# A change to a kernel

A Trainium2 kernel in raw Bass for eight cores. Each change is traced through the code before it is run; then its result is given, and at the end why.

## The inputs

The reference program's inputs, by name, type and shape, before any split over the cores:

~~~text
L0_attn_hidden_states: float32 [8, 2048, 1024]
L0_attn_Wq: float32 [256, 1024]
L0_attn_Wk: float32 [256, 1024]
L0_attn_Wv: float32 [1024, 1024]
L0_attn_Wo: float32 [1024, 1024]
L0_attn_g_weight: float32 [64]
L0_ffn_W1: float32 [4096, 1024]
L0_ffn_b1: float32 [4096]
L0_ffn_W2: float32 [1024, 4096]
L0_ffn_b2: float32 [1024]
~~~

## The kernel

This version passes the check below. Parts that the changes do not touch are left out, as marked.

~~~python
import contextlib
import math
import numpy as np
import concourse.bass as bass
import concourse.mybir as mybir
from concourse.bass_utils import run_bass_kernel_spmd
F32 = mybir.dt.float32
BF16 = mybir.dt.bfloat16
AF = mybir.ActivationFunctionType
ALU = mybir.AluOpType
AX = mybir.AxisListType.X
T = 2048
D = 1024
E = 64
FF = 4096
NT = 16
KD = 8
NI = 32
NJ = 32
SC = 1.0 / math.sqrt(32.0)
BI = 4.0 / math.sqrt(32.0)
KB = 1024
SBUF_BASE = 16512
EMPTIED_BY = {"q": "D", "k": "D", "qk": "D", "qg": "A", "qv": "A", "s": "A",
              "vk": "A", "v": "A", "kx": "A", "q2": "A", "vv": "A", "v1": "A", "t": "A",
              "wo": "D", "th": "D"}
TH_SLOT = 26
TH2_J = 20
def ln_tiles(i):
    if i == 0:
        return (5,)
    if i == 1:
        return (6, 7)
    return (i + 6,) if i <= 9 else ()
def turned_first(i):
    return (i + 4,) if i in (1, 2) else (i + 5,) if 3 <= i <= 10 else ()
def turned_late(i):
    return {0: (4,), 2: (7,)}.get(i, ())
def own_unit(n):
    if 16 <= n < 28:
        return ("kx", n)
    return ("v", n) if n % 16 == 15 else ("vk", n)
def side_unit(i):
    B, ph = i // 4, i % 4
    if i < 16:
        base = 16 + 4 * (B - 1)
        if ph == 2:
            return ("qk", B + 1)
        if ph == 3:
            return ("qv" if B else "qg", B + 1)
        if B:
            return (("vv", base), ("v1", base + 2))[ph]
    elif B < 7 and ph in (1, 2):
        return (("qk", "qg")[ph - 1], B + 1)
    return None
def side_value(B):
    return 16 + 4 * (B - 2) + 3
def value_unit(n):
    if not 16 <= n < 28:
        return own_unit(n)
    m, r = divmod(n - 16, 4)
    return (("vv", n), ("vv", n - 1), ("v1", n), ("qv", m + 2))[r]
def square_unit(B):
    return ("qv" if 2 <= B <= 4 else "qg", B)
N_FIRST = 18
N_SETUP = 27
def unit_table():
    order = [("q", 0), ("k", 0), ("qg", 0)]
    for i in range(NI):
        order += [("s", i)]
        if i == 0:
            order += [("vk", 0)]
        order += [("t", t) for t in turned_first(i)]
        if i + 1 < NI:
            order += [own_unit(i + 1)]
            if (i + 1) % 16:
                order += [("q2", i + 1)]
        order += [("t", t) for t in turned_late(i)]
        if i >= 19:
            order += [("wo", i - 3)]
        if side_unit(i) is not None:
            order += [side_unit(i)]
        if i == TH_SLOT:
            order += [("th", 0)]
    return order + [("wo", 29), ("wo", 30), ("wo", 31)]
UNITS = unit_table()
UID = {u: n for n, u in enumerate(UNITS)}
A_DONE = []
D_DONE = []
# ... lines 90 to 92 left out
PAIR_NO = [(n - UID[("s", 31)]) % 2 for n in range(len(UNITS))]
# ... lines 94 to 97 left out
LAST_ON_PAIR = [max([m for m in range(n) if PAIR_NO[m] == PAIR_NO[n]], default=None)
                for n in range(len(UNITS))]
LOADS = [("a1", n) for n in range(16)] + [("t1", n) for n in range(13)]
LOADS += [("t2", 0), ("t1", 13), ("t2", 1), ("t1", 14), ("t2", 2), ("t1", 15)]
LOADS += [("t2", n) for n in range(3, 16)]
LID = {x: n for n, x in enumerate(LOADS)}
STG = [n % 2 for n in range(len(LOADS))]
STG[LID[("t2", 14)]] = 1
STG[LID[("t2", 15)]] = 1
ORD = [STG[:n + 1].count(STG[n]) for n in range(len(LOADS))]
Q_BEFORE = {("a1", 2): 3, ("a1", 6): 4, ("a1", 9): 5, ("a1", 13): 6, ("t1", 1): 7}
T_PE = 4
A1_DVE = list(range(10, 16))
A1_ACT = list(range(16, 26))
def updates(i):
    return i + 1 if i < 15 else i
def pair_of(g):
    if g < 4:
        return ("SS", "ST", "ST", "W")[g]
    return ("SS", "ST", "W", "Y")[g % 4]
def build_program():
    nc = bass.Bass("TRN2", target_bir_lowering=False)
    x_d = nc.dram_tensor("x", [T, D], F32, kind="ExternalInput").ap()
    wqk_d = nc.dram_tensor("wqk", [2, 128, KD, 256], F32, kind="ExternalInput").ap()
    wv_d = nc.dram_tensor("wv", [2, KD, 128, 512], F32, kind="ExternalInput").ap()
    wo_d = nc.dram_tensor("wo", [KD, 2, 128, 512], F32, kind="ExternalInput").ap()
    g_d = nc.dram_tensor("g128", [128, 1], F32, kind="ExternalInput").ap()
    w1_d = nc.dram_tensor("w1r", [16, 4, 128, 512], F32, kind="ExternalInput").ap()
    b1_d = nc.dram_tensor("b1r", [128, 32], F32, kind="ExternalInput").ap()
    w2_d = nc.dram_tensor("w2r", [16, 4, 128, 512], F32, kind="ExternalInput").ap()
    b2_d = nc.dram_tensor("b2r", [1, D], F32, kind="ExternalInput").ap()
    out_d = nc.dram_tensor("out", [T, D], F32, kind="ExternalOutput").ap()
    res_scr = nc.dram_tensor("res_scr", [T, D], F32, kind="Internal").ap()
    def at(name, shape, dt, off_kb):
        return nc.alloc_sbuf_tensor_at(name, shape, dt,
                                       offset=SBUF_BASE + int(off_kb * KB))
# ... lines 134 to 152 left out
    wv = at("wv_sb", [128, 2, KD, 512], BF16, 84)
    xr = at("xr", [128, 4, D], F32, 60)
    xn_tm = at("xn_tm", [128, 2, D], BF16, 200)
    ident = at("ident", [128, 128], BF16, 196.25)
    hio = at("hio", [128, 8], F32, 48.25)
    htmp = at("htmp", [128, 8], F32, 48.5)
    hmask = at("hmask", [128, 8], F32, 48.75)
    wo = at("wo_sb", [128, KD, D], BF16, 100)
    yT = at("yT", [128, NT, KD, 128], BF16, 116)
    qblk = at("qblk", [128, 2, 8, 512], BF16, 148)
    qkT = at("qkT", [128, 2, 2, 512], BF16, 164)
    vk = at("vk", [128, 2, 1024], BF16, 168)
    v2 = at("v2", [128, 12, 512], BF16, 48)
# ... lines 166 to 168 left out
    Am = at("Am", [128, 2, 8, 128], BF16, 181)
    qf1 = at("qf1", [128, 2, 2, 512], BF16, 185)
    st0 = at("st0", [128, 512], BF16, 189)
    st1 = at("st1", [128, 2, 256], BF16, 190)
    ysq = at("ysq", [128, 512], BF16, 191)
    ytm = at("ytm", [128, 2, 512], BF16, 192)
    L0 = at("L0", [128, 8, 8, 16], BF16, 194)
    L1 = at("L1", [128, 8, 8], BF16, 196)
    KX = at("KX", [128, 8, 64], BF16, 196.5)
    tril = at("tril", [128, 128], BF16, 197.5)
    tril05 = at("tril05", [128, 128], BF16, 197.75)
    tio = at("tio", [128, 8, 16], F32, 198)
    Ix = at("Ix", [128, 8, 25], BF16, 198.5)
    Bh = at("Bh", [128, 8], F32, 199)
    mio = at("mio", [128, 2, 4], F32, 199.25)
    mtmp = at("mtmp", [128, 4], F32, 199.5)
    m1 = at("m1", [128, 2, 4], F32, 199.75)
    C_G, C_EPS, C_BI, C_Z, C_O, C_J = 0, 1, 2, 3, 4, 12
    C_S1, C_S2, C_TH, C_T1, C_T1N, C_T2, C_T2N = 5, 6, 7, 8, 9, 10, 11
    C_A1, C_A2 = 16, 32
    C_B1 = 48
    C_ST = 80
    C_MV = 104
    C_SD = 108
    C_RC = 110
    C_SS = 112
    C_SR = 128
    C_RI = 144
    C_ONES = 256
    def cc(col, n=1):
        return consts[:, col:col + n]
    nc.const_aps.register(F32, 0.0, cc(C_Z))
    nc.const_aps.register(F32, 1.0, cc(C_O))
    pSS = nc.alloc_psum_tensor("pSS", [128, 1024], F32)
    pST = nc.alloc_psum_tensor("pST", [128, 1024], F32)
    pY = nc.alloc_psum_tensor("pY", [128, 1024], F32)
    pW = nc.alloc_psum_tensor("pW", [128, 1024], F32)
    PAIR = {"SS": pSS, "ST": pST, "Y": pY, "W": pW}
    def out_bank(n):
        t = (pSS, pSS, pST, pST, pW, pW, pY, pY)[n % 8]
        return t[:, 512 * (n % 2):512 * (n % 2) + 512]
    def bank(key, half=0):
        t = (pSS, pW, pY)[PAIR_NO[UID[key]]]
        return t[:, 512 * half:512 * half + 512]
    def banks(key):
        return (pSS, pW, pY)[PAIR_NO[UID[key]]][:]
    ctx = contextlib.ExitStack()
    def S(name):
        return ctx.enter_context(nc.semaphore(name))
    class Ring:
        def __init__(self, name, k):
            self.s = [S(f"{name}{n}") for n in range(k)]
        def inc(self, dma, i):
            dma.then_inc(self.s[i % len(self.s)], 16)
        def wait_done(self, e, i):
            e.wait_ge(self.s[i % len(self.s)], 16 * (i // len(self.s) + 1))
    dC = S("dC"); dB2 = S("dB2"); dX = Ring("dX", 4); dA2 = Ring("dA2", 2)
    dQK = [S("dQK0"), S("dQK1")]; dV0 = [S("dV0a"), S("dV0b")]; dV1 = [S("dV1a"), S("dV1b")]; dWO = S("dWO")
    dQS = S("dQS"); dQP = S("dQP"); dQR = S("dQR"); dYT = Ring("dYT", 2); dXS = Ring("dXS", 2)
    dRS = Ring("dRS", 2); dRL = Ring("dRL", 2); dO = Ring("dO", 2)
    dL = [S("dL0"), S("dL1")]
    sIO = S("sIO"); sMS = S("sMS"); sSU = S("sSU")
    sLB = S("sLB"); sLA = S("sLA"); sLS = S("sLS"); sLR = S("sLR"); sXN = S("sXN")
    pWU = S("pWU"); pYD = S("pYD"); pU = S("pU"); pH = S("pH")
    pTH = S("pTH"); pO = S("pO"); pT = S("pT")
    aT = S("aT"); aW = S("aW"); aYS = S("aYS"); aRS = S("aRS"); aS0 = S("aS0")
    sA1 = S("sA1"); sA1D = S("sA1D"); sA2 = S("sA2"); aG = S("aG")
    dQM = S("dQM"); dMK = S("dMK"); dW = S("dW"); dKF = S("dKF"); dRD = S("dRD"); dRC = S("dRC")
    dNM = S("dNM"); dS1 = S("dS1"); sTR = S("sTR"); sTH = S("sTH"); sTC = S("sTC")
    sWOG = S("sWOG"); sT1 = S("sT1"); sT2 = S("sT2"); sTA = S("sTA")
    dRB = S("dRB"); dRX = S("dRX"); dOE = S("dOE")
    def load_done(e, key):
        n = LID[key]
        e.wait_ge(dL[STG[n]], 16 * ORD[n])
    def unit_filled(e, key):
        e.wait_ge(pWU, UID[key] + 1)
    def unit_emptied(e, key):
        if EMPTIED_BY[key[0]] == "A":
            e.wait_ge(aW, A_DONE[UID[key]])
        else:
            e.wait_ge(dW, D_DONE[UID[key]])
    def bank_free(e, key):
        m = LAST_ON_PAIR[UID[key]]
        if m is not None:
            unit_emptied(e, UNITS[m])
    def q_ready(e, B):
        unit_emptied(e, ("qk" if B else "q", B))
    def k_ready(e, B):
        unit_emptied(e, ("qk" if B else "k", B))
    TURN = (pW, pSS, pST, pY)
    def turned(e, t):
        if t < T_PE:
            e.wait_ge(aT, t + 1)
        else:
            unit_emptied(e, ("t", t))
    def values(n):
        return v2[:, n - 16, :] if 16 <= n < 28 else vk[:, n % 2, 0:512]
    def q_block(e, B, heads, done):
        q_ready(e, B)
        for h in heads:
            e.dma_start(out=qblk[16 * h:16 * h + 16, B % 2, h, :],
                        in_=qkT[16 * h:16 * h + 16, B % 2, 0, :]).then_inc(done, 16)
    def sync_stream(e):
        def x_in(t):
            dX.inc(e.dma_start(out=xr[:, t % 4, :],
                               in_=x_d[t * 128:(t + 1) * 128, :]), t)
        def x_next(t):
            e.wait_ge(sXN, t + 1)
            if t == 0:
                e.wait_ge(dQK[0], 16)
            elif t <= 2:
                e.wait_ge(dV0[t - 1], 16)
            if t + 4 < NT:
                x_in(t + 4)
        for t in range(4):
            x_in(t)
        e.dma_start(out=cc(C_G), in_=g_d).then_inc(dC, 16)
        e.dma_start(out=consts[:, C_B1:C_B1 + 32], in_=b1_d).then_inc(dC, 16)
        def q_raw(B):
            q_ready(e, B)
            for g in range(2):
                e.dma_start(out=qf1[64:128, B % 2, g, :],
                            in_=qkT[64 * g:64 * g + 64, B % 2, 0, :]).then_inc(dQR, 16)
        def y_out(i):
            e.wait_ge(dNM, i + 1)
            if i >= 2:
                dYT.wait_done(e, i - 2)
            dYT.inc(e.dma_start(
                out=yT[:, i % 16, 4 * (i // 16):4 * (i // 16) + 4, :],
                in_=ytm[:, i % 2, :].rearrange("p (b i) -> p b i", b=4, i=128),
                transpose=True), i)
        def res_out(c):
            unit_emptied(e, ("wo", 16 + c))
            dRS.inc(e.dma_start(out=res_scr[c * 128:(c + 1) * 128, :],
                                in_=rst[:, c % 2, :]), c)
        for t in range(3):
            x_next(t)
        e.wait_ge(sMS, 4)
        q_raw(0)
        for t in (3, 4):
            x_next(t)
        for i in range(NI):
            if i >= 1:
                y_out(i - 1)
            for t in ln_tiles(i):
                x_next(t)
            if side_unit(i) is not None and side_unit(i)[0] == "qk":
                q_block(e, i // 4 + 1, range(4), dQS)
                q_raw(i // 4 + 1)
            if i >= 19:
                res_out(i - 19)
        y_out(31)
        dYT.wait_done(e, 31)
        for n in range(16):
            if n < 3:
# ... lines 324 to 341 left out
        def final_out(n):
            t, dh = (n % 16), n // 16
            e.wait_ge(dOE, n + 1)
            dO.inc(e.dma_start(out=out_d[t * 128:(t + 1) * 128,
                                         dh * 512:(dh + 1) * 512],
                               in_=osb[:, n % 2, :]), n)
# ... lines 348 to 359 left out
    def gp_stream(e):
        e.iota(tio[:].rearrange("p a b -> p (a b)"), [[1, 128]], base=0,
               channel_multiplier=-1,
               allow_small_or_imprecise_dtypes=True).then_inc(sIO, 1)
        e.iota(hio[:], [[-16, 8]], base=0, channel_multiplier=1,
               allow_small_or_imprecise_dtypes=True).then_inc(sIO, 1)
        e.iota(mio[:, 0, :], [[-8, 4]], base=0, channel_multiplier=1,
               allow_small_or_imprecise_dtypes=True).then_inc(sIO, 1)
        e.iota(mio[:, 1, :], [[-16, 4]], base=-64, channel_multiplier=1,
               allow_small_or_imprecise_dtypes=True).then_inc(sIO, 1)
        e.wait_ge(sSU, N_FIRST)
        e.memset(m1[:], 0.0).then_inc(sMS, 1)
        e.memset(kf1[:].rearrange("p a g t -> p (a g t)"), 1.0).then_inc(sMS, 1)
        e.memset(qf1[:].rearrange("p a g t -> p (a g t)"), 1.0).then_inc(sMS, 1)
        e.memset(qblk[:, 1, :, :].rearrange("p h t -> p (h t)").bitcast(F32),
                 0.0).then_inc(sMS, 1)
        for t in range(3):
            dX.wait_done(e, t)
        e.dma_start(out=wqk[:, 0, :, :], in_=wqk_d[0]).then_inc(dQK[0], 16)
        dX.wait_done(e, 3)
        for n in range(2):
            e.dma_start(out=wv[:, 0, 4 * n:4 * n + 4, :],
                        in_=wv_d[0, 4 * n:4 * n + 4].rearrange("k p f -> p k f")
                        ).then_inc(dV0[n], 16)
        def slot(i):
            e.wait_ge(dMK, i + 1)
        for n in range(2):
            slot(n)
            e.dma_start(out=wv[:, 1, 4 * n:4 * n + 4, :],
                        in_=wv_d[1, 4 * n:4 * n + 4].rearrange("k p f -> p k f")
                        ).then_inc(dV1[n], 16)
        q_block(e, 1, range(4, 8), dQP)
        for n, i in enumerate((3, 4, 5, 7)):
            if i == 7:
                q_block(e, 2, range(4, 8), dQP)
            slot(i)
            e.dma_start(
                out=wo[:, 2 * n:2 * n + 2, :].rearrange("p k (h f) -> p (k h) f",
                                                        h=2, f=512),
                in_=wo_d[2 * n:2 * n + 2].rearrange("k h p f -> p (k h) f")
            ).then_inc(dWO, 16)
        slot(8)
        e.dma_start(out=wqk[:, 1, :, :], in_=wqk_d[1]).then_inc(dQK[1], 16)
        e.dma_start(out=b2bc[:], in_=b2_d.broadcast_to([128, D])).then_inc(dB2, 16)
        for n, (kind, u) in enumerate(LOADS):
            if (kind, u) in Q_BEFORE:
                q_block(e, Q_BEFORE[(kind, u)], range(4, 8), dQP)
            before = [m for m in range(n) if STG[m] == STG[n]]
            if before:
                was, wu = LOADS[before[-1]]
                if was == "a1" and wu < len(A1_DVE):
                    e.wait_ge(sA1D, wu + 1)
                elif was == "a1":
                    e.wait_ge(sA1, wu + 1 - len(A1_DVE))
                else:
                    e.wait_ge({"t1": sT1, "t2": sT2}[was], wu + 1)
            src = w1_d[u] if kind in ("a1", "t1") else w2_d[u]
            e.dma_start(out=stg[:, STG[n], :].rearrange("p (m f) -> p m f", m=4, f=512),
                        in_=src.rearrange("m p f -> p m f")).then_inc(dL[STG[n]], 16)
    def vec_stream(e):
        su = [0]
        def pub(ins):
            su[0] += 1
            ins.then_inc(sSU, 1)
        def fence():
            e.wait_ge(sSU, su[0])
        def ln_a(t):
            dX.wait_done(e, t)
            s6 = C_ST + 12 * (t % 2)
            e.bn_stats(cc(s6, 6), xr[:, t % 4, 0:512]).then_inc(sLB, 1)
            e.bn_stats(cc(s6 + 6, 6), xr[:, t % 4, 512:1024]).then_inc(sLB, 1)
            e.wait_ge(sLB, 2 * t + 2)
            e.bn_aggr(cc(C_MV + 2 * (t % 2), 2), cc(s6, 12)).then_inc(sLA, 1)
        def ln_b(t):
            e.wait_ge(sLS, t + 1)
            e.reciprocal(cc(C_RC + t % 2), cc(C_SD + t % 2)).then_inc(sLR, 1)
            if t >= T_PE + 2:
                unit_filled(e, ("t", t - 2))
            elif t >= 2:
                e.wait_ge(pT, t - 1)
            e.wait_ge(sLR, t + 1)
            e.tensor_scalar(xn_tm[:, t % 2, :], xr[:, t % 4, :],
                            cc(C_MV + 2 * (t % 2)), cc(C_RC + t % 2),
                            ALU.subtract, ALU.mult).then_inc(sXN, 1)
        pub(e.memset(cc(C_EPS), 1e-5))
        pub(e.memset(cc(C_BI), BI))
# ... lines 446 to 457 left out
        pub(e.scalar_tensor_tensor(hmask[:], hio[:], 15.0, htmp[:], ALU.is_le,
                                   ALU.mult))
        pub(e.tensor_reduce(Bh[:], Ix[:, :, 0:16], AX, ALU.add))
        pub(e.tensor_copy(L0[:, :, 0, :], Ix[:, :, 0:16]))
        ixw = Ix[:, :, 1:17]
        window = bass.AP(ixw.tensor, ixw.offset,
                         [list(ixw.ap[0]), [25, 8], [1, 7], [1, 16]])
        pub(e.tensor_tensor(L0[:, :, 1:8, :],
                            Ix[:, :, 0:16].unsqueeze(2).broadcast_to([128, 8, 7, 16]),
                            window, ALU.add))
        pub(e.tensor_tensor(L1[:], Ix[:, :, 0:8], Ix[:, :, 8:16], ALU.add))
        pub(e.tensor_copy(KX[:, :, 0:24], Ix[:, :, 0:24]))
        pub(e.tensor_copy(KX[:, :, 24:48], Ix[:, :, 1:25]))
        fence()
        pub(e.scalar_tensor_tensor(KX[:, :, 48:64], Ix[:, :, 0:16], 2.0,
                                   Bh[:].unsqueeze(2).broadcast_to([128, 8, 16]),
                                   ALU.mult, ALU.subtract))
        assert su[0] == N_FIRST
        ln_a(0)
        ln_a(1)
        ln_b(0)
        ln_a(2)
        ln_b(1)
        ln_a(3)
        ln_b(2)
        ln_b(3)
        e.wait_ge(sIO, 4)
        e.wait_ge(sMS, 1)
        pub(e.tensor_scalar(mtmp[0:32], mio[0:32, 0, :], 0.0, 1.0 / 32, ALU.is_ge,
                            ALU.mult))
        pub(e.tensor_scalar(mtmp[32:64], mio[32:64, 0, :], 32.0, 1.0 / 32, ALU.is_ge,
                            ALU.mult))
        pub(e.tensor_scalar(mtmp[64:128], mio[64:128, 1, :], 0.0, 0.25, ALU.is_ge,
                            ALU.mult))
        fence()
        pub(e.scalar_tensor_tensor(m1[0:32, 0, :], mio[0:32, 0, :], 7.0, mtmp[0:32],
                                   ALU.is_le, ALU.mult))
        pub(e.scalar_tensor_tensor(m1[32:64, 1, :], mio[32:64, 0, :], 39.0,
                                   mtmp[32:64], ALU.is_le, ALU.mult))
        pub(e.scalar_tensor_tensor(
            m1[64:128, :, :], mio[64:128, 1, :].unsqueeze(1).broadcast_to([64, 2, 4]),
            15.0, mtmp[64:128].unsqueeze(1).broadcast_to([64, 2, 4]), ALU.is_le,
            ALU.mult))
        pub(e.memset(m1[32:33, 0, :], 1.0))
        pub(e.memset(m1[0:1, 1, :], 1.0))
        pub(e.tensor_scalar(tril05[:], t2, 0.0, 0.5, ALU.is_ge, ALU.mult))
        assert su[0] == N_SETUP
        def empty_first(kind, half):
            unit_filled(e, (kind, 0))
            e.tensor_copy(qkT[:, 0, half, :], bank((kind, 0))).then_inc(dW, 1)
        def empty_qk(B):
            unit_filled(e, ("qk", B))
            e.tensor_copy(qkT[:, B % 2, :, :].rearrange("p a t -> p (a t)"),
                          banks(("qk", B))).then_inc(dW, 1)
        def features_k(i):
            b = i % 2
            unit_emptied(e, own_unit(i))
            kx = vk[:, b, 512:1024].rearrange("p (h f) -> p h f", h=8, f=64)
            k16 = kx[:, :, 0:16]
            p0 = list(k16.ap[0])
            e.tensor_tensor(kf0[:, b, :, 0, :], k16, kx[:, :, 48:64], ALU.mult)
            e.tensor_tensor(
                kf0[:, b, :, 2:8:2, :],
                bass.AP(k16.tensor, k16.offset, [p0, [64, 8], [0, 3], [1, 16]]),
                bass.AP(k16.tensor, k16.offset + 2, [p0, [64, 8], [2, 3], [1, 16]]),
                ALU.mult)
            e.tensor_tensor(
                kf0[:, b, :, 1:8:2, :],
                bass.AP(k16.tensor, k16.offset, [p0, [64, 8], [0, 4], [1, 16]]),
                bass.AP(k16.tensor, k16.offset + 24, [p0, [64, 8], [2, 4], [1, 16]]),
                ALU.mult)
            o1 = kf1[:, b, :, :]
            q1 = list(o1.ap[0])
            e.tensor_tensor(
                bass.AP(o1.tensor, o1.offset, [q1, [160, 2], [8, 4], [1, 8]]),
                bass.AP(k16.tensor, k16.offset, [p0, [256, 2], [64, 4], [1, 8]]),
                bass.AP(k16.tensor, k16.offset + 8, [p0, [256, 2], [64, 4], [1, 8]]),
                ALU.mult)
            e.tensor_copy(
                bass.AP(o1.tensor, o1.offset + 64, [q1, [128, 2], [16, 4], [1, 16]]),
                bass.AP(k16.tensor, k16.offset, [p0, [256, 2], [64, 4], [1, 16]])
            ).then_inc(dKF, 1)
        def rms_and_scale(i):
            b = i % 2
            e.wait_ge(aRS, i + 1)
            ri = cc(C_RI + 8 * b, 8)
            e.reciprocal(ri, cc(C_SR + 8 * b, 8)).then_inc(dRC, 1)
            if i >= 2:
                dYT.wait_done(e, i - 2)
            e.wait_ge(dRC, i + 1)
            e.tensor_tensor(
                ytm[:, b, :].rearrange("p (h f) -> p h f", h=8, f=E),
                pY[:, 512 * b:512 * b + 512].rearrange("p (h f) -> p h f", h=8, f=E),
                ri.unsqueeze(2).broadcast_to([128, 8, E]), ALU.mult).then_inc(dNM, 1)
        def empty_wo(i):
            c = i - 16
            unit_filled(e, ("wo", i))
            if c >= 2:
                dRS.wait_done(e, c - 2)
            e.tensor_copy(rst[:, c % 2, :], banks(("wo", i))).then_inc(dW, 1)
        def abs_sum(key, col):
            load_done(e, key)
            e.tensor_reduce(cc(col), stg[:, STG[LID[key]], :], AX, ALU.add,
                            apply_absolute_value=True).then_inc(sA1D, 1)
        def abs_sum2(n):
            dA2.wait_done(e, n)
            e.tensor_reduce(cc(C_A2 + n), stg2[:, n % 2, :], AX, ALU.add,
                            apply_absolute_value=True).then_inc(sA2, 1)
        def threshold(src, n, col):
            e.tensor_scalar(cc(C_TH), src, 1.0 / (FF * D), 1e-8, ALU.mult,
                            ALU.max).then_inc(sTH, 1)
            e.wait_ge(sTH, n + 1)
            e.tensor_scalar(cc(col), cc(C_TH), 0.5, None, ALU.mult).then_inc(sTC, 1)
            e.tensor_scalar(cc(col + 1), cc(C_TH), -0.5, None,
                            ALU.mult).then_inc(sTC, 1)
            e.wait_ge(sTC, 2 * n + 2)
        tern = [0]
        def ternary(dst, key, col, done, part=slice(0, 2048)):
            load_done(e, key)
            src = stg[:, STG[LID[key]], part]
            dst = dst[:, part]
            e.tensor_single_scalar(dst, src, cc(col + 1), ALU.is_lt).then_inc(sTA, 1)
            tern[0] += 1
            e.wait_ge(sTA, tern[0])
            last = e.scalar_tensor_tensor(dst, src, cc(col), dst, ALU.is_gt,
                                          ALU.subtract)
            if part.stop == 2048:
                last.then_inc(done, 1)
        def ternary1(u, part=slice(0, 2048)):
            if u >= 3:
                e.wait_ge(pH, 4 * (u - 2))
            s = (2 * u) % 6
            ternary(w1t[:, s:s + 2, :, :].rearrange("p s k f -> p (s k f)"),
                    ("t1", u), C_T1, sT1, part)
        def ternary2(u):
            if u == 0:
                for c in (14, 15):
                    dRS.wait_done(e, c)
            if u >= 4:
                e.wait_ge(pH, {4: 56, 5: 60}.get(u, 64))
            if u >= 14:
                e.wait_ge(pO, 16)
            ternary(w2t[u][:].rearrange("p j f -> p (j f)"), ("t2", u), C_T2, sT2)
        empty_first("q", 0)
        q_ready(e, 0)
        for h in range(8):
            e.tensor_scalar(qblk[:, 0, h, :], qkT[:, 0, 0, :], hmask[:, h:h + 1], None,
                            ALU.mult).then_inc(dQM, 1)
        empty_first("k", 1)
        ln_a(4)
        e.wait_ge(sMS, 2)
        for i in range(NI):
            B = i // 4
            b = i % 2
            unit_emptied(e, ("s", i))
            e.tensor_tensor(Am[:, b, :, :], Am[:, b, :, :],
                            tril[:].unsqueeze(1).broadcast_to([128, 8, 128]),
                            ALU.mult).then_inc(dMK, 1)
            if i == 0:
                ln_b(4)
# ... lines 618 to 626 left out
            if i % 16 < 15:
                e.wait_ge(pU, updates(i))
                e.tensor_tensor(
                    st1[:].rearrange("p g (j f) -> p g j f", j=4, f=E),
                    pST[:, 512:1024].rearrange("p (g j f) -> p g j f", g=2, j=4, f=E),
                    m1[:].unsqueeze(3).broadcast_to([128, 2, 4, E]),
                    ALU.mult).then_inc(dS1, 1)
            if i >= 19:
                empty_wo(i - 3)
            if side_unit(i) is not None and side_unit(i)[0] == "qk":
                empty_qk(B + 1)
            if i in A1_DVE:
                n = A1_DVE.index(i)
                abs_sum(("a1", n), C_A1 + n)
            e.wait_ge(aYS, i + 1)
            e.tensor_reduce(cc(C_SS + 8 * b, 8),
                            ysq[:].rearrange("p (h f) -> p h f", h=8, f=E),
                            AX, ALU.add).then_inc(dRD, 1)
            for t in ln_tiles(i)[1:]:
                ln_a(t)
                ln_b(t)
            if i in (16, 17):
                e.wait_ge(dWO, 64)
                e.wait_ge(dC, 32)
                for k in range(4 * (i - 16), 4 * (i - 16) + 4):
                    e.tensor_scalar(wo[:, k, :], wo[:, k, :], cc(C_G), None,
                                    ALU.mult).then_inc(sWOG, 1)
            if i == TH_SLOT - 1:
                e.wait_ge(sA1, len(A1_ACT))
                e.wait_ge(sA1D, len(A1_DVE))
                e.tensor_reduce(cc(C_S1), cc(C_A1, 16), AX, ALU.add).then_inc(sTR, 1)
            if i == TH_SLOT:
                unit_filled(e, ("th", 0))
                e.tensor_copy(cc(C_S1), bank(("th", 0))[:, 0:1]).then_inc(dW, 1)
                unit_emptied(e, ("th", 0))
                threshold(cc(C_S1), 0, C_T1)
# ... lines 663 to 675 left out
        e.wait_ge(sA2, 16)
        e.tensor_reduce(cc(C_S2), cc(C_A2, 16), AX, ALU.add).then_inc(sTR, 1)
        e.wait_ge(pTH, 1)
        threshold(PAIR[pair_of(2 * TH2_J)][:, 0:1], 1, C_T2)
# ... lines 680 to 689 left out
        for n in range(32):
# ... lines 691 to 695 left out
            e.tensor_tensor(res[:, n % 2, :], res[:, n % 2, :],
                            b2bc[:, dh * 512:dh * 512 + 512], ALU.add).then_inc(dRB, 1)
            dXS.wait_done(e, n)
            e.wait_ge(dRB, n + 1)
            e.tensor_tensor(res[:, n % 2, :], res[:, n % 2, :], xs[:, n % 2, :],
                            ALU.add).then_inc(dRX, 1)
            e.wait_ge(pO, n + 1)
            if n >= 2:
                dO.wait_done(e, n - 2)
            e.wait_ge(dRX, n + 1)
            e.tensor_tensor(osb[:, n % 2, :], out_bank(n), res[:, n % 2, :],
                            ALU.add).then_inc(dOE, 1)
    def sca_stream(e):
        e.wait_ge(sSU, 4)
        e.activation(cc(C_J), cc(C_Z), AF.Sqrt)
        def ln_sqrt(t):
            e.wait_ge(sLA, t + 1)
            e.activation(cc(C_SD + t % 2), cc(C_MV + 2 * (t % 2) + 1), AF.Sqrt,
                         bias=cc(C_EPS)).then_inc(sLS, 1)
        def empty_own(n):
            key = own_unit(n)
            unit_filled(e, key)
            if key[0] == "vk":
                ins = e.copy(vk[:, n % 2, :], banks(key))
            elif key[0] == "v":
                ins = e.copy(vk[:, n % 2, 0:512], bank(key))
            else:
                ins = e.copy(vk[:, n % 2, 512:1024], bank(key))
            ins.then_inc(aW, 1)
        def empty_turned(t):
            unit_filled(e, ("t", t))
            e.copy(xnT[:, t, :, :].rearrange("p k f -> p (k f)"),
                   banks(("t", t))).then_inc(aW, 1)
        def features_q(n):
            unit_filled(e, ("q2", n))
            e.activation(qf0[:, n % 2, :, :].rearrange("p h f -> p (h f)"),
                         banks(("q2", n)), AF.Square).then_inc(aW, 1)
        def empty_side(key):
            kind, n = key
            unit_filled(e, key)
            if kind == "vv":
                ins = e.copy(v2[:, n - 16:n - 14, :].rearrange("p c f -> p (c f)"),
                             banks(key))
            elif kind == "v1":
                ins = e.copy(v2[:, n - 16, :], bank(key))
            else:
                e.activation(qf1[0:32, n % 2, 0, :], bank(key)[0:32, :], AF.Square)
                ins = e.activation(qf1[32:64, n % 2, 1, :], bank(key)[32:64, :],
                                   AF.Square)
                if kind == "qv":
                    ins = e.copy(values(side_value(n)), bank(key, 1))
            ins.then_inc(aW, 1)
        def rms_sqrt(i):
            e.wait_ge(dRD, i + 1)
            e.activation(cc(C_SR + 8 * (i % 2), 8), cc(C_SS + 8 * (i % 2), 8), AF.Sqrt,
                         scale=1.0 / E, bias=cc(C_EPS)).then_inc(aRS, 1)
        def abs_sum(key, col, done):
            load_done(e, key)
            buf = stg[:, STG[LID[key]], :]
            e.activation(buf, buf, AF.Abs, accum_out=cc(col)).then_inc(done, 1)
        def turn_out(t):
            e.wait_ge(pT, t + 1)
            e.copy(xnT[:, t, :, :].rearrange("p k f -> p (k f)"),
                   TURN[t][:]).then_inc(aT, 1)
# ... lines 760 to 763 left out
        turn_out(3)
        e.wait_ge(sMS, 3)
        empty_side(("qg", 0))
        for i in range(NI):
# ... lines 768 to 794 left out
            e.activation(ysq[:], pY[:, 512 * b:512 * b + 512],
                         AF.Square).then_inc(aYS, 1)
            if side_unit(i) is not None and side_unit(i)[0] != "qk":
                empty_side(side_unit(i))
# ... lines 799 to 808 left out
    def ten_stream(e):
        def proj_q_or_k(dst, B, o):
            hf, t0 = B // 4, 4 * (B % 4)
            for kd in range(KD):
                mm = e.matmul(dst, wqk[:, hf, kd, o:o + 128],
                              xnT[:, t0:t0 + 4, kd, :],
                              start=(kd == 0), stop=(kd == KD - 1))
            return mm
        def proj_v(dst, n):
            hf, c = n // 16, n % 16
            for sem in (dV0, dV1)[hf]:
                e.wait_ge(sem, 16)
            turned(e, c)
            for kd in range(KD):
                mm = e.matmul(dst, xnT[:, c, kd, :], wv[:, hf, kd, :],
                              start=(kd == 0), stop=(kd == KD - 1))
            return mm
        def own(n):
            key = own_unit(n)
            B, c4 = n // 4, n % 4
            bank_free(e, key)
            if key[0] != "kx":
                mm = proj_v(bank(key), n)
            if key[0] != "v":
                k_ready(e, B)
                mm = e.matmul(bank(key, 1 if key[0] == "vk" else 0),
                              qkT[:, B % 2, 1, 128 * c4:128 * c4 + 128],
                              KX[:].rearrange("p h f -> p (h f)"),
                              start=True, stop=True)
            mm.then_inc(pWU, 1)
        def spread_q(n):
            key = ("q2", n)
            B, c4 = n // 4, n % 4
            bank_free(e, key)
            q_ready(e, B)
            for h in range(8):
                mm = e.matmul(banks(key)[:, 128 * h:128 * h + 128],
                              L0[:, h, :, :].rearrange("p o i -> p (o i)"),
                              qkT[:, B % 2, 0, 128 * c4:128 * c4 + 128],
                              start=True, stop=True)
            mm.then_inc(pWU, 1)
        def turn(dst, t):
            e.wait_ge(sXN, t + 1)
            for kd in range(KD):
                mm = e.matmul(dst[:, 128 * kd:128 * kd + 128],
                              xn_tm[:, t % 2, 128 * kd:128 * kd + 128], ident[:],
                              start=True, stop=True)
            return mm
        def turn_unit(t):
            bank_free(e, ("t", t))
            turn(banks(("t", t)), t).then_inc(pWU, 1)
        def first(kind, o):
            key = (kind, 0)
            if kind == "q":
                e.wait_ge(dQK[0], 16)
                for t in range(4):
                    turned(e, t)
            proj_q_or_k(bank(key), 0, o).then_inc(pWU, 1)
        def side(key):
            kind, n = key
            bank_free(e, key)
            if kind == "qk":
# ... lines 871 to 874 left out
                proj_q_or_k(bank(key, 0), n, 0)
                mm = proj_q_or_k(bank(key, 1), n, 128)
            elif kind == "vv":
                proj_v(bank(key, 0), n)
                mm = proj_v(bank(key, 1), n + 1)
            elif kind == "v1":
                mm = proj_v(bank(key), n)
            else:
                q_ready(e, n)
                mm = e.matmul(bank(key)[0:64, :], L1[:].rearrange("p h i -> p (h i)"),
                              qkT[:, n % 2, 0, :], start=True, stop=True)
                if kind == "qv":
                    mm = proj_v(bank(key, 1), side_value(n))
            mm.then_inc(pWU, 1)
        def scores(i):
            B, c4 = i // 4, i % 4
            key = ("s", i)
            bank_free(e, key)
            if c4 == 0:
                if B == 0:
                    e.wait_ge(dQM, 8)
                else:
                    e.wait_ge(dQS, 64 * B)
                    e.wait_ge(dQP, 64 * B)
                k_ready(e, B)
            for n in range(2):
                mm = e.matmul(bank(key, n),
                              qkT[:, B % 2, 1, 128 * c4:128 * c4 + 128],
                              qblk[:, B % 2, 4 * n:4 * n + 4,
                                   128 * c4:128 * c4 + 128],
                              start=True, stop=True)
            mm.then_inc(pWU, 1)
        def y_before(i):
            b, B, c4 = i % 2, i // 4, i % 4
            yb = pY[:, 512 * b:512 * b + 512]
            if i >= 2:
                e.wait_ge(dNM, i - 1)
            unit_emptied(e, value_unit(i))
            e.matmul(yb, tril05[:], values(i), start=True, stop=False,
                     skip_group_check=True)
            if i % 16 == 0:
                return
            unit_emptied(e, ("q2", i))
            if c4 == 0 or i % 16 == 1:
                unit_emptied(e, square_unit(B))
                e.wait_ge(dQR, 32 * (B + 1))
            e.wait_ge(aS0, updates(i - 1))
            e.wait_ge(dS1, updates(i - 1))
            for g in range(2):
                e.matmul(yb[:, 256 * g:256 * g + 256],
                         qf1[:, B % 2, g, 128 * c4:128 * c4 + 128],
                         st1[:, g, :], start=False, stop=False,
                         skip_group_check=True)
            for h in range(8):
                e.matmul(yb[:, E * h:E * h + E], qf0[:, b, h, :],
                         st0[:, E * h:E * h + E], start=False, stop=False,
                         skip_group_check=True)
        def y_within(i):
            b = i % 2
            yb = pY[:, 512 * b:512 * b + 512]
            e.wait_ge(dMK, i + 1)
            for h in range(8):
                mm = e.matmul(yb[:, E * h:E * h + E], Am[:, b, h, :],
                              values(i)[:, E * h:E * h + E], start=False, stop=True,
                              skip_group_check=True)
            mm.then_inc(pYD, 1)
        def update(i):
            b = i % 2
            first = i % 16 == 0
            e.wait_ge(dKF, updates(i))
            for h in range(8):
                e.matmul(pST[:, E * h:E * h + E],
# ... lines 947 to 955 left out
        def proj_out(i):
# ... lines 957 to 962 left out
            else:
                bank_free(e, key)
            dYT.wait_done(e, i)
            e.wait_ge(sWOG, KD)
            for dh in range(2):
# ... lines 968 to 971 left out
            mm.then_inc(pWU, 1)
        e.wait_ge(sSU, N_FIRST)
        for t in range(T_PE):
            turn(TURN[t][:], t).then_inc(pT, 1)
# ... lines 976 to 978 left out
        for i in range(NI):
            more = i + 1 < NI
            scores(i)
            if i == 0:
                own(0)
                own(1)
                e.wait_ge(sSU, N_SETUP)
            for t in turned_first(i):
                turn_unit(t)
            y_before(i)
            if more and i:
                own(i + 1)
            if i % 16 < 15:
                update(i)
            if (i + 1) % 16 and more:
                spread_q(i + 1)
            for t in turned_late(i):
# ... lines 996 to 1006 left out
        def up(j):
            e.wait_ge(sT1, j // 2 + 1)
            for p in range(2):
# ... lines 1010 to 1016 left out
                elif g >= 5:
                    e.wait_ge(aG, g - (2 if g < 7 else 3))
                ps = PAIR[pair_of(g)]
                if j == TH2_J and p == 0:
# ... lines 1021 to 1039 left out
        def down_free(n):
            if n < 8:
                e.wait_ge(aG, 61 + n // 2)
            else:
                e.wait_ge(dOE, n - 7)
        def down(n, j):
            t, dh = n % 16, n // 16
            return e.matmul(out_bank(n), hT[:, j, 128 * t:128 * t + 128],
                            w2t[8 * dh + j // 4][:, j % 4, :],
                            start=(j == 0), stop=(j == NJ - 1))
# ... lines 1050 to 1073 left out
def kernel(L0_attn_hidden_states, L0_attn_Wq, L0_attn_Wk, L0_attn_Wv,
           L0_attn_Wo, L0_attn_g_weight, L0_ffn_W1, L0_ffn_b1, L0_ffn_W2,
           L0_ffn_b2):
    def f32(a):
        return np.asarray(a, dtype=np.float32)
    def packed(a):
        return np.ascontiguousarray(a)
# ... lines 1081 to 1086 left out
    g128 = packed(np.tile(f32(L0_attn_g_weight), 2).reshape(128, 1))
# ... lines 1088 to 1104 left out
~~~

## The check

Each version is built for the chip and then run in the instruction-level simulator with its race detector on. The run must end, and the outputs must be finite and agree with the reference within bounds. A version can fail by a data race, a semaphore race, a deadlock, NaN or inf, wrong values, a read of memory that it has not written, or a refusal by the build. The simulator fills memory that was never written with NaN and refuses most reads of bytes that still belong to an earlier tile.

## Change 1, to the kernel above

~~~diff
--- before.py
+++ after.py
@@ -62,8 +62,8 @@
     return (("vv", n), ("vv", n - 1), ("v1", n), ("qv", m + 2))[r]
 def square_unit(B):
     return ("qv" if 2 <= B <= 4 else "qg", B)
-N_FIRST = 18
-N_SETUP = 27
+N_FIRST = 19
+N_SETUP = 30
 def unit_table():
     order = [("q", 0), ("k", 0), ("qg", 0)]
     for i in range(NI):
@@ -105,7 +105,6 @@
 STG[LID[("t2", 14)]] = 1
 STG[LID[("t2", 15)]] = 1
 ORD = [STG[:n + 1].count(STG[n]) for n in range(len(LOADS))]
-Q_BEFORE = {("a1", 2): 3, ("a1", 6): 4, ("a1", 9): 5, ("a1", 13): 6, ("t1", 1): 7}
 T_PE = 4
 A1_DVE = list(range(10, 16))
 A1_ACT = list(range(16, 26))
@@ -173,7 +172,7 @@
     ysq = at("ysq", [128, 512], BF16, 191)
     ytm = at("ytm", [128, 2, 512], BF16, 192)
     L0 = at("L0", [128, 8, 8, 16], BF16, 194)
-    L1 = at("L1", [128, 8, 8], BF16, 196)
+    L1 = at("L1", [128, 3, 4, 8], BF16, 196)
     KX = at("KX", [128, 8, 64], BF16, 196.5)
     tril = at("tril", [128, 128], BF16, 197.5)
     tril05 = at("tril05", [128, 128], BF16, 197.75)
@@ -181,7 +180,7 @@
     Ix = at("Ix", [128, 8, 25], BF16, 198.5)
     Bh = at("Bh", [128, 8], F32, 199)
     mio = at("mio", [128, 2, 4], F32, 199.25)
-    mtmp = at("mtmp", [128, 4], F32, 199.5)
+    mtmp = at("mtmp", [128, 2, 4], F32, 199.5)
     m1 = at("m1", [128, 2, 4], F32, 199.75)
     C_G, C_EPS, C_BI, C_Z, C_O, C_J = 0, 1, 2, 3, 4, 12
     C_S1, C_S2, C_TH, C_T1, C_T1N, C_T2, C_T2N = 5, 6, 7, 8, 9, 10, 11
@@ -224,7 +223,7 @@
             e.wait_ge(self.s[i % len(self.s)], 16 * (i // len(self.s) + 1))
     dC = S("dC"); dB2 = S("dB2"); dX = Ring("dX", 4); dA2 = Ring("dA2", 2)
     dQK = [S("dQK0"), S("dQK1")]; dV0 = [S("dV0a"), S("dV0b")]; dV1 = [S("dV1a"), S("dV1b")]; dWO = S("dWO")
-    dQS = S("dQS"); dQP = S("dQP"); dQR = S("dQR"); dYT = Ring("dYT", 2); dXS = Ring("dXS", 2)
+    dYT = Ring("dYT", 2); dXS = Ring("dXS", 2)
     dRS = Ring("dRS", 2); dRL = Ring("dRL", 2); dO = Ring("dO", 2)
     dL = [S("dL0"), S("dL1")]
     sIO = S("sIO"); sMS = S("sMS"); sSU = S("sSU")
@@ -233,7 +232,7 @@
     pTH = S("pTH"); pO = S("pO"); pT = S("pT")
     aT = S("aT"); aW = S("aW"); aYS = S("aYS"); aRS = S("aRS"); aS0 = S("aS0")
     sA1 = S("sA1"); sA1D = S("sA1D"); sA2 = S("sA2"); aG = S("aG")
-    dQM = S("dQM"); dMK = S("dMK"); dW = S("dW"); dKF = S("dKF"); dRD = S("dRD"); dRC = S("dRC")
+    dQM = S("dQM"); dQR = S("dQR"); dMK = S("dMK"); dW = S("dW"); dKF = S("dKF"); dRD = S("dRD"); dRC = S("dRC")
     dNM = S("dNM"); dS1 = S("dS1"); sTR = S("sTR"); sTH = S("sTH"); sTC = S("sTC")
     sWOG = S("sWOG"); sT1 = S("sT1"); sT2 = S("sT2"); sTA = S("sTA")
     dRB = S("dRB"); dRX = S("dRX"); dOE = S("dOE")
@@ -263,11 +262,6 @@
             unit_emptied(e, ("t", t))
     def values(n):
         return v2[:, n - 16, :] if 16 <= n < 28 else vk[:, n % 2, 0:512]
-    def q_block(e, B, heads, done):
-        q_ready(e, B)
-        for h in heads:
-            e.dma_start(out=qblk[16 * h:16 * h + 16, B % 2, h, :],
-                        in_=qkT[16 * h:16 * h + 16, B % 2, 0, :]).then_inc(done, 16)
     def sync_stream(e):
         def x_in(t):
             dX.inc(e.dma_start(out=xr[:, t % 4, :],
@@ -284,11 +278,6 @@
             x_in(t)
         e.dma_start(out=cc(C_G), in_=g_d).then_inc(dC, 16)
         e.dma_start(out=consts[:, C_B1:C_B1 + 32], in_=b1_d).then_inc(dC, 16)
-        def q_raw(B):
-            q_ready(e, B)
-            for g in range(2):
-                e.dma_start(out=qf1[64:128, B % 2, g, :],
-                            in_=qkT[64 * g:64 * g + 64, B % 2, 0, :]).then_inc(dQR, 16)
         def y_out(i):
             e.wait_ge(dNM, i + 1)
             if i >= 2:
@@ -301,20 +290,13 @@
             unit_emptied(e, ("wo", 16 + c))
             dRS.inc(e.dma_start(out=res_scr[c * 128:(c + 1) * 128, :],
                                 in_=rst[:, c % 2, :]), c)
-        for t in range(3):
-            x_next(t)
-        e.wait_ge(sMS, 4)
-        q_raw(0)
-        for t in (3, 4):
+        for t in range(5):
             x_next(t)
         for i in range(NI):
             if i >= 1:
                 y_out(i - 1)
             for t in ln_tiles(i):
                 x_next(t)
-            if side_unit(i) is not None and side_unit(i)[0] == "qk":
-                q_block(e, i // 4 + 1, range(4), dQS)
-                q_raw(i // 4 + 1)
             if i >= 19:
                 res_out(i - 19)
         y_out(31)
@@ -365,14 +347,12 @@
                allow_small_or_imprecise_dtypes=True).then_inc(sIO, 1)
         e.iota(mio[:, 0, :], [[-8, 4]], base=0, channel_multiplier=1,
                allow_small_or_imprecise_dtypes=True).then_inc(sIO, 1)
-        e.iota(mio[:, 1, :], [[-16, 4]], base=-64, channel_multiplier=1,
+        e.iota(mio[:, 1, :], [[-16, 4]], base=0, channel_multiplier=1,
                allow_small_or_imprecise_dtypes=True).then_inc(sIO, 1)
         e.wait_ge(sSU, N_FIRST)
         e.memset(m1[:], 0.0).then_inc(sMS, 1)
         e.memset(kf1[:].rearrange("p a g t -> p (a g t)"), 1.0).then_inc(sMS, 1)
         e.memset(qf1[:].rearrange("p a g t -> p (a g t)"), 1.0).then_inc(sMS, 1)
-        e.memset(qblk[:, 1, :, :].rearrange("p h t -> p (h t)").bitcast(F32),
-                 0.0).then_inc(sMS, 1)
         for t in range(3):
             dX.wait_done(e, t)
         e.dma_start(out=wqk[:, 0, :, :], in_=wqk_d[0]).then_inc(dQK[0], 16)
@@ -388,10 +368,7 @@
             e.dma_start(out=wv[:, 1, 4 * n:4 * n + 4, :],
                         in_=wv_d[1, 4 * n:4 * n + 4].rearrange("k p f -> p k f")
                         ).then_inc(dV1[n], 16)
-        q_block(e, 1, range(4, 8), dQP)
-        for n, i in enumerate((3, 4, 5, 7)):
-            if i == 7:
-                q_block(e, 2, range(4, 8), dQP)
+        for n, i in enumerate((3, 4, 5, 6)):
             slot(i)
             e.dma_start(
                 out=wo[:, 2 * n:2 * n + 2, :].rearrange("p k (h f) -> p (k h) f",
@@ -402,8 +379,6 @@
         e.dma_start(out=wqk[:, 1, :, :], in_=wqk_d[1]).then_inc(dQK[1], 16)
         e.dma_start(out=b2bc[:], in_=b2_d.broadcast_to([128, D])).then_inc(dB2, 16)
         for n, (kind, u) in enumerate(LOADS):
-            if (kind, u) in Q_BEFORE:
-                q_block(e, Q_BEFORE[(kind, u)], range(4, 8), dQP)
             before = [m for m in range(n) if STG[m] == STG[n]]
             if before:
                 was, wu = LOADS[before[-1]]
@@ -465,7 +440,11 @@
         pub(e.tensor_tensor(L0[:, :, 1:8, :],
                             Ix[:, :, 0:16].unsqueeze(2).broadcast_to([128, 8, 7, 16]),
                             window, ALU.add))
-        pub(e.tensor_tensor(L1[:], Ix[:, :, 0:8], Ix[:, :, 8:16], ALU.add))
+        pub(e.tensor_tensor(L1[:, 2, :, :], Ix[:, 0:4, 0:8], Ix[:, 0:4, 8:16], ALU.add))
+        pub(e.tensor_tensor(
+            L1[:, 0:2, :, :],
+            Ix[:, 4:8, 0:8].unsqueeze(1).broadcast_to([128, 2, 4, 8]),
+            Ix[:, 4:8, 8:16].unsqueeze(1).broadcast_to([128, 2, 4, 8]), ALU.add))
         pub(e.tensor_copy(KX[:, :, 0:24], Ix[:, :, 0:24]))
         pub(e.tensor_copy(KX[:, :, 24:48], Ix[:, :, 1:25]))
         fence()
@@ -483,23 +462,25 @@
         ln_b(3)
         e.wait_ge(sIO, 4)
         e.wait_ge(sMS, 1)
-        pub(e.tensor_scalar(mtmp[0:32], mio[0:32, 0, :], 0.0, 1.0 / 32, ALU.is_ge,
+        pub(e.tensor_scalar(mtmp[0:64, 0, :], mio[0:64, 1, :], 0.0, 0.25, ALU.is_ge,
                             ALU.mult))
-        pub(e.tensor_scalar(mtmp[32:64], mio[32:64, 0, :], 32.0, 1.0 / 32, ALU.is_ge,
-                            ALU.mult))
-        pub(e.tensor_scalar(mtmp[64:128], mio[64:128, 1, :], 0.0, 0.25, ALU.is_ge,
-                            ALU.mult))
+        pub(e.tensor_scalar(mtmp[64:96, 0, :], mio[64:96, 0, :], 64.0, 1.0 / 32,
+                            ALU.is_ge, ALU.mult))
+        pub(e.tensor_scalar(mtmp[0:32, 1, :], mio[0:32, 0, :], 0.0, 1.0 / 32,
+                            ALU.is_ge, ALU.mult))
+        pub(e.tensor_scalar(mtmp[64:128, 1, :], mio[64:128, 1, :], 64.0, 0.25,
+                            ALU.is_ge, ALU.mult))
         fence()
-        pub(e.scalar_tensor_tensor(m1[0:32, 0, :], mio[0:32, 0, :], 7.0, mtmp[0:32],
-                                   ALU.is_le, ALU.mult))
-        pub(e.scalar_tensor_tensor(m1[32:64, 1, :], mio[32:64, 0, :], 39.0,
-                                   mtmp[32:64], ALU.is_le, ALU.mult))
-        pub(e.scalar_tensor_tensor(
-            m1[64:128, :, :], mio[64:128, 1, :].unsqueeze(1).broadcast_to([64, 2, 4]),
-            15.0, mtmp[64:128].unsqueeze(1).broadcast_to([64, 2, 4]), ALU.is_le,
-            ALU.mult))
-        pub(e.memset(m1[32:33, 0, :], 1.0))
-        pub(e.memset(m1[0:1, 1, :], 1.0))
+        pub(e.scalar_tensor_tensor(m1[0:64, 0, :], mio[0:64, 1, :], 15.0,
+                                   mtmp[0:64, 0, :], ALU.is_le, ALU.mult))
+        pub(e.scalar_tensor_tensor(m1[64:96, 0, :], mio[64:96, 0, :], 71.0,
+                                   mtmp[64:96, 0, :], ALU.is_le, ALU.mult))
+        pub(e.scalar_tensor_tensor(m1[0:32, 1, :], mio[0:32, 0, :], 7.0,
+                                   mtmp[0:32, 1, :], ALU.is_le, ALU.mult))
+        pub(e.scalar_tensor_tensor(m1[64:128, 1, :], mio[64:128, 1, :], 79.0,
+                                   mtmp[64:128, 1, :], ALU.is_le, ALU.mult))
+        pub(e.memset(m1[96:97, 0, :], 1.0))
+        pub(e.memset(m1[32:33, 1, :], 1.0))
         pub(e.tensor_scalar(tril05[:], t2, 0.0, 0.5, ALU.is_ge, ALU.mult))
         assert su[0] == N_SETUP
         def empty_first(kind, half):
@@ -509,6 +490,15 @@
             unit_filled(e, ("qk", B))
             e.tensor_copy(qkT[:, B % 2, :, :].rearrange("p a t -> p (a t)"),
                           banks(("qk", B))).then_inc(dW, 1)
+        def block_q(B):
+            q_ready(e, B)
+            for h in range(8):
+                e.tensor_scalar(qblk[:, B % 2, h, :], qkT[:, B % 2, 0, :],
+                                hmask[:, h:h + 1], None, ALU.mult).then_inc(dQM, 1)
+        def raw_q(B):
+            for g in range(2):
+                e.tensor_copy(qf1[64 * g:64 * g + 64, B % 2, g, :],
+                              qkT[64 * g:64 * g + 64, B % 2, 0, :]).then_inc(dQR, 1)
         def features_k(i):
             b = i % 2
             unit_emptied(e, own_unit(i))
@@ -529,12 +519,12 @@
             o1 = kf1[:, b, :, :]
             q1 = list(o1.ap[0])
             e.tensor_tensor(
-                bass.AP(o1.tensor, o1.offset, [q1, [160, 2], [8, 4], [1, 8]]),
+                bass.AP(o1.tensor, o1.offset + 64, [q1, [64, 2], [8, 4], [1, 8]]),
                 bass.AP(k16.tensor, k16.offset, [p0, [256, 2], [64, 4], [1, 8]]),
                 bass.AP(k16.tensor, k16.offset + 8, [p0, [256, 2], [64, 4], [1, 8]]),
                 ALU.mult)
             e.tensor_copy(
-                bass.AP(o1.tensor, o1.offset + 64, [q1, [128, 2], [16, 4], [1, 16]]),
+                bass.AP(o1.tensor, o1.offset, [q1, [192, 2], [16, 4], [1, 16]]),
                 bass.AP(k16.tensor, k16.offset, [p0, [256, 2], [64, 4], [1, 16]])
             ).then_inc(dKF, 1)
         def rms_and_scale(i):
@@ -599,13 +589,11 @@
                 e.wait_ge(pO, 16)
             ternary(w2t[u][:].rearrange("p j f -> p (j f)"), ("t2", u), C_T2, sT2)
         empty_first("q", 0)
-        q_ready(e, 0)
-        for h in range(8):
-            e.tensor_scalar(qblk[:, 0, h, :], qkT[:, 0, 0, :], hmask[:, h:h + 1], None,
-                            ALU.mult).then_inc(dQM, 1)
+        block_q(0)
         empty_first("k", 1)
         ln_a(4)
-        e.wait_ge(sMS, 2)
+        e.wait_ge(sMS, 3)
+        raw_q(0)
         for i in range(NI):
             B = i // 4
             b = i % 2
@@ -635,6 +623,8 @@
                 empty_wo(i - 3)
             if side_unit(i) is not None and side_unit(i)[0] == "qk":
                 empty_qk(B + 1)
+                block_q(B + 1)
+                raw_q(B + 1)
             if i in A1_DVE:
                 n = A1_DVE.index(i)
                 abs_sum(("a1", n), C_A1 + n)
@@ -739,8 +729,8 @@
             elif kind == "v1":
                 ins = e.copy(v2[:, n - 16, :], bank(key))
             else:
-                e.activation(qf1[0:32, n % 2, 0, :], bank(key)[0:32, :], AF.Square)
-                ins = e.activation(qf1[32:64, n % 2, 1, :], bank(key)[32:64, :],
+                e.activation(qf1[64:96, n % 2, 0, :], bank(key)[64:96, :], AF.Square)
+                ins = e.activation(qf1[0:32, n % 2, 1, :], bank(key)[0:32, :],
                                    AF.Square)
                 if kind == "qv":
                     ins = e.copy(values(side_value(n)), bank(key, 1))
@@ -881,7 +871,8 @@
                 mm = proj_v(bank(key), n)
             else:
                 q_ready(e, n)
-                mm = e.matmul(bank(key)[0:64, :], L1[:].rearrange("p h i -> p (h i)"),
+                mm = e.matmul(bank(key)[0:96, :],
+                              L1[:].rearrange("p g h i -> p (g h i)"),
                               qkT[:, n % 2, 0, :], start=True, stop=True)
                 if kind == "qv":
                     mm = proj_v(bank(key, 1), side_value(n))
@@ -891,11 +882,7 @@
             key = ("s", i)
             bank_free(e, key)
             if c4 == 0:
-                if B == 0:
-                    e.wait_ge(dQM, 8)
-                else:
-                    e.wait_ge(dQS, 64 * B)
-                    e.wait_ge(dQP, 64 * B)
+                e.wait_ge(dQM, 8 * (B + 1))
                 k_ready(e, B)
             for n in range(2):
                 mm = e.matmul(bank(key, n),
@@ -917,7 +904,7 @@
             unit_emptied(e, ("q2", i))
             if c4 == 0 or i % 16 == 1:
                 unit_emptied(e, square_unit(B))
-                e.wait_ge(dQR, 32 * (B + 1))
+                e.wait_ge(dQR, 2 * (B + 1))
             e.wait_ge(aS0, updates(i - 1))
             e.wait_ge(dS1, updates(i - 1))
             for g in range(2):
@@ -983,9 +970,9 @@
                 own(0)
                 own(1)
                 e.wait_ge(sSU, N_SETUP)
+            y_before(i)
             for t in turned_first(i):
                 turn_unit(t)
-            y_before(i)
             if more and i:
                 own(i + 1)
             if i % 16 < 15:
~~~

### Trace

1. Hunks in order.
- `N_FIRST` 18→19, `N_SETUP` 27→30 (`sSU`).
- `Q_BEFORE` removed.
- `L1` becomes [128,3,4,8]; `mtmp` becomes [128,2,4].
- `dQS`, `dQP` removed; `dQR` now counts DVE copies.
- `q_block`, `q_raw` and their SP calls removed, with SP's `sMS` 4 wait.
- Pool: `mio[:,1]` base 0; the `qblk[:,1]` memset goes; `wo` slots (3,4,5,6); `q_block` calls go.
- DVE setup: two `L1` writes, four `mtmp` and four `m1` writes, memsets at partitions 96 and 32.
- New `block_q` (reads `qkT`, `hmask`; writes `qblk`; `dQM`) and `raw_q` (writes `qf1`; `dQR`), called for B=0 and after each `empty_qk`; `sMS` 2→3.
- `features_k`: new `kf1` offsets.
- `empty_side`: squares to `qf1[64:96,…,0]` and `qf1[0:32,…,1]`.
- `side`: matmul to `bank[0:96]`.
- `scores` waits `dQM` 8(B+1); `y_before` waits `dQR` 2(B+1).
- `y_before` moves ahead of `turn_unit`.

2. Counts and sizes. One more `pub` before the first assert gives 19. After it come 4+4+2+1=11, giving 30. `L1` is 96×2=192 B at 196 KiB and `ident` starts 256 B later. `mtmp` is 32 B. All fit.

3. Does the new row layout agree on all sides?
- Group 0: raw q in rows 0:64 with mask p−16j in [0,15] at 0.25; squares in rows 64:96 with p−8j in [64,71]; ones in row 96.
- Group 1: squares in rows 0:32; ones in row 32; raw q in rows 64:128 with p−16j in [64,79].
- The declaration of `kf1` is left out. The old strides (products at 0 and 160, raw at 64 and 192) show 128 columns a group.
- New products land at 64 and 128, which is group 0 column 64 and group 1 column 0. Raw k lands at 0 and 192, which is group 1 column 64. Columns 96 and 128+32 keep the memset 1.0.
- `L1` columns 0:32 hold heads 4–7 and columns 64:96 hold heads 0–3, matching the two `Square` reads.
- The `m1` memsets touch partitions that the neighbouring `scalar_tensor_tensor` writes of that group skip; `fence()` separates `mtmp` writes from reads.
The layout is consistent.

4. Operand legality. Partition starts are 0, 32, 64 and 96. Each new two-input DVE op has both inputs at the same start partition. `raw_q` copies within the same partitions, SBUF to SBUF. The matmul output is 96 partitions × 512 fp32, one bank. ACT reads and writes the same partitions 64:96. No ground for a refusal appears.

5. Ordering of `block_q` and `raw_q`.
- Read of `qkT`: `q_ready` waits `dW` for the `empty_qk` copy just before, and `raw_q` follows that wait.
- `raw_q(0)` against Pool's `qf1` memset, the third `sMS` increment: closed by `e.wait_ge(sMS, 3)`.
- Overwrite of `qblk[:, (B+1)%2]` and `qf1[…,(B+1)%2]`, last read by block B−1: `empty_qk` waits `pWU` for ("qk",B+1), filled at i=4B+2 (i<16) or 4B+1, after `scores(4B−1)` and `y_before(4B−1)`. The Trainium skill, "TensorE: Matmul & The Clock Gate", states that matmuls start and end in program order, so those reads are finished.
- `qblk[:,1]` has lost its memset, but `block_q` writes all 128 partitions of all eight heads.
- DVE and ACT write disjoint rows of `qf1`: 0:64 against 64:96, and 64:128 against 0:32.
- `dQM` is 8 after block 0, 16 after i=2 (needed at `scores(4)`), 64 for B=7. `dQR` is 2 at `y_before(1)`, 4 at `y_before(4)`, 10 at `y_before(17)`. Only DVE increments either.
- The later overwrite of `qkT` by `empty_qk` follows the chain `dQM`/`dQR` → PE → `pWU`.

6. `hmask` was read only once, before the loop. It is now read at i=2, 6, 10, 14, 17, 21, 25. Does it still hold the mask then?
- `hmask = at("hmask", [128, 8], F32, 48.75)` covers bytes 49920–49951 above the base.
- `v2 = at("v2", [128, 12, 512], BF16, 48)` covers 49152–61439, and `v2[:, 0, :]` covers 49152–50175. `hmask` lies on elements 384–399 of that row.
- The only printed write under the name `hmask` is the setup `scalar_tensor_tensor`.
- `side_unit(4)`: B=1, ph=0, base=16, giving ("vv",16). `empty_side` then runs `e.copy(v2[:, n - 16:n - 14, :]…, banks(key))`, which is `v2[:, 0:2, :]`, on all partitions.
- i=2: `block_q(1)` reads the intact mask. Its order before the ACT write is `dQM` 16 → `scores(4)` → ("vv",16) on `pWU` → ACT.
- i=6: `side_unit(6)` is ("qk",2), so `block_q(2)` reads `hmask[:, h:h + 1]`.
- Is the ACT write ordered with that read? DVE at i=5 runs `unit_emptied(e, ("s", 5))`. ("s",5) follows ("vv",16) in `UNITS` and both are emptied by "A", so the `aW` value waited for lies past the `v2` copy. The write always comes first, so this is no race.
The read at i=6 therefore always takes bytes last written as `v2`. They hold bf16 value projections, not the 0/1 mask, and the same holds for blocks 3 to 7.

7. The moved `y_before(i)`: can it wait on something that needs `turn_unit` of the same trip?
- i=0 has no `turned_first`.
- i=1: it needs `dS1` 1, `aS0` 1, `dQR` 2 and the units ("vk",1), ("q2",1), ("qg",0), all ahead of ("s",1). `ln_b(7)` needs ("t",5), but it stands at the end of DVE trip 1, which `y_before(1)` does not wait for.
- i=5: `dS1` 5 comes from DVE trip 4, whose `ln_b(10)` needs ("t",8) from PE trip 3.
- The place of `rms_and_scale` in the DVE loop and lines 768–794 of `sca_stream` are left out.
- `yb` is guarded by its own `e.wait_ge(dNM, i - 1)`.
The printed lines show no cycle.

8. Waits lost with the removed blocks. SP loses `sMS` 4 and `q_ready`; `x_next`, `y_out` and `res_out` carry their own waits. Only three `sMS` increments remain and no printed wait exceeds 3. Pool loses `q_ready` 1–7. The `stg` loads keep their `sA1D`/`sA1`/`sT1`/`sT2` waits. The last `wo` load, to 112–116 KiB, now follows `slot(6)`; no printed tensor shares that range, and allocation lines 134–152 are left out.

9. Weighing. Steps 2–5, 7 and 8 show no fault on the printed lines. Step 6 shows one that is certain on every schedule: `block_q(2)` at i=6 reads `hmask` after `v2` has taken its bytes, ordered through `aW`. The simulator refuses most reads of bytes that belong to another tile, so the run is expected to stop there. If that read were let through, `qblk` would be scaled by garbage and wrong values would follow as the second-ranked outcome. The forecast is a read of memory holding another tile's data.

Verdict before the run: it reads memory that it has not written, or goes out of bounds (chance of passing: 2 in 100).

### Result

The version read memory that it had not written, or went out of bounds.

~~~text
RuntimeError: Attempt to read data for sbuf tensor hmask_77 (id: 40) accessed memory that's potentially conflicting with
  - v2_83 (line 131, 
~~~

## Trying a fix

Step 6 found it: the message, cut after "(line 131,", names the refused `hmask_77` and conflicting `v2_83`. A repair must give `hmask` bytes unshared through trip 25. Moving it once beats rebuilding it; beside `m1`, the range 199.875 to 199.90625 is free among printed tensors.

~~~diff
--- before.py
+++ after.py
@@ -156,5 +156,5 @@
     hio = at("hio", [128, 8], F32, 48.25)
     htmp = at("htmp", [128, 8], F32, 48.5)
-    hmask = at("hmask", [128, 8], F32, 48.75)
+    hmask = at("hmask", [128, 8], F32, 199.875)
     wo = at("wo_sb", [128, KD, D], BF16, 100)
     yT = at("yT", [128, NT, KD, 128], BF16, 116)
~~~

`m1` ends 96 bytes before the new place and `xn_tm` starts 96 bytes after its end, so every `block_q` should find the setup mask. `hio` and `htmp` stay under `v2`, but only setup reads them. The left-out allocations could still claim these bytes, though `m1` next to them must survive to trip 30. The moved `y_before` and the earlier `wo` load are a smaller risk, since the first refusal may have hidden a fault there. A pass is likely. Chance of passing: 85 in 100.

The patched version passed the check.

The run confirms that the mask outlives its last read at i = 25 and that the refusal hid no second fault in the check; the patched version was not run on a chip. The patch cures the fault and gives up nothing: no wait is added and the change stands whole. The free range is a claim about printed tensors; the try said that left-out allocations could claim it.

## Why change 1 failed

The deciding rule is that most reads, this one among them, may not take bytes of a tensor under its old name while those bytes still belong to another tensor that has since overwritten them. It comes from the check, which refuses such a read; the overlap comes from the code.

Before the change, the eight `hmask` reads stood ahead of the loop and were ordered before every `v2` write through `dQM`. Later blocks came from the `q_block` DMAs, which need no mask.

By the code a chip would be harmed too: `qblk` for blocks 2 to 7 would be scaled by bf16 value pairs read as fp32 (not run).

The trace in hindsight. Step 6 decided it by the right cause: its byte ranges and elements 384–399 recount correctly. Its claim that the `v2` copy always comes first rests on `A_DONE` and on ACT loop lines, both left out.

Steps 3, 7 and 8 also leaned on left-out lines: the `kf1` declaration, the places of `rms_and_scale` and `ln_b(10)`, and the allocations near the last `wo` load. The patched version differs from the failing one only in the address of `hmask`, so in the simulator the new layout, the moved `y_before` and the earlier `wo` slot pass together; none was run alone. The trace named no second fault.

To carry over. When a change moves the read of a setup constant from before a loop into it, in a kernel with hand-placed SBUF offsets, compute that tensor's byte range against every other allocation and find the first write of any overlapping tensor before the new last read.
